# A change to a kernel

A Trainium2 kernel in Tile. Each change is traced through the code before it is run; then its result is given, and at the end why.

## The inputs

The reference program's inputs, by name, type and shape:

~~~text
x: float32 [4, 512, 32, 32]
L0_conv_w_q: float32 [512, 512]
L0_conv_w_k: float32 [512, 512]
L0_conv_w_v: float32 [512, 512]
L0_conv_w_head: float32 [8, 8]
L0_conv_in_gamma: float32 [8]
L0_conv_in_beta: float32 [8]
L0_conv_w_proj: float32 [512, 512]
L0_conv_b_proj: float32 [512]
L1_conv_q_params: float32 [2, 9]
L1_conv_fc_w: float32 [512, 9]
L1_conv_fc_b: float32 [512]
L2_conv_Wq: float32 [512, 512]
L2_conv_bq: float32 [512]
L2_conv_Wkv: float32 [1024, 512]
L2_conv_bkv: float32 [1024]
L2_conv_Wp: float32 [512, 512]
L2_conv_bp: float32 [512]
L3_conv_mempool: float32 [2048, 512]
~~~

## The kernel

This version passes the check below. Parts that the changes do not touch are left out, as marked.

~~~python
import math
from contextlib import ExitStack
import concourse.bass as bass
import concourse.tile as tile
from concourse import mybir
from concourse.masks import make_identity
from concourse._compat import with_exitstack
F32 = mybir.dt.float32
AF = mybir.ActivationFunctionType
ALU = mybir.AluOpType
AX = mybir.AxisListType
PSUM = bass.MemoryType.PSUM
P = 128
B = 4
C = 512
T = 1024
KC = C // P
TC = T // P
NB = 512
NH = 8
HD = C // NH
GSZ = C // 32
QB = 2
NQ = 9
NL = 2
NI = 2048
IC = NI // P
TOPK = 8
# ... lines 29 to 36 stand in the diff
    nc = tc.nc
    out_v = out.rearrange("b (k p) h w -> b p k (h w)", p=P)
    x_v = a["x"].rearrange("b (k p) h w -> b p k (h w)", p=P)
    const = ctx.enter_context(tc.tile_pool(name="const", bufs=1))
    small = ctx.enter_context(tc.tile_pool(name="small", bufs=4))
    stage = ctx.enter_context(ExitStack())
# ... lines 43 to 49 stand in the diff
    def small_ps(name):
        return ps_s.tile([P, 2 * NB], F32, tag="sc", name=name)
    def chan(src, name):
        t = const.tile([P, KC], F32, tag=name, name=name)
        nc.scalar.dma_start(out=t, in_=src)
        return t
    whp = const.tile([P, NH], F32, tag="whp", name="whp")
# ... lines 57 to 60 left out
    gamma = const.tile([P, NH], F32, tag="gamma", name="gamma")
    nc.scalar.dma_start(out=gamma, in_=a["in_gamma"].partition_broadcast(P))
    beta = const.tile([P, NH], F32, tag="beta", name="beta")
# ... lines 64 to 69 left out
    fcw = const.tile([NQ, C], F32, tag="fcw", name="fcw")
    nc.scalar.dma_start(out=fcw, in_=a["fc_w"])
    qpar = const.tile([B, NL * NQ], F32, tag="qpar", name="qpar")
    nc.scalar.dma_start(out=qpar, in_=a["q_params"].partition_broadcast(B))
    ident = const.tile([P, P], F32, tag="ident", name="ident")
    make_identity(nc, ident)
    ones = const.tile([P, P], F32, tag="ones", name="ones")
    nc.gpsimd.memset(ones, 1.0)
    mhalf = const.tile([P, NH], F32, tag="mhalf", name="mhalf")
    nc.gpsimd.memset(mhalf, -0.5)
    gavg = const.tile([P, P], F32, tag="gavg", name="gavg")
    nc.gpsimd.memset(gavg, 1.0 / GSZ)
    gavg_v = gavg.rearrange("p (g i) -> p g i", i=GSZ)
    nc.gpsimd.affine_select(
        out=gavg_v, in_=gavg_v, compare_op=ALU.is_ge, fill=0.0, base=0,
        pattern=[[-GSZ, P // GSZ], [0, GSZ]], channel_multiplier=1,
    )
    nc.gpsimd.affine_select(
        out=gavg_v, in_=gavg_v, compare_op=ALU.is_ge, fill=0.0, base=GSZ - 1,
        pattern=[[GSZ, P // GSZ], [0, GSZ]], channel_multiplier=-1,
    )
    NQ16 = P // NH
    wmix = const.tile([P, NH, NQ16], F32, tag="wmix", name="wmix")
    nc.gpsimd.memset(wmix, SCALE)
    nc.gpsimd.affine_select(
        out=wmix, in_=wmix, compare_op=ALU.is_ge, fill=0.0, base=0,
        pattern=[[0, NH], [-NH, NQ16]], channel_multiplier=1,
    )
    nc.gpsimd.affine_select(
        out=wmix, in_=wmix, compare_op=ALU.is_ge, fill=0.0, base=NH - 1,
# ... lines 100 to 106 stand in the diff
        )
    def group_coeffs_parts(mean, var, tag):
        ps = small_ps(f"gps_{tag}")
# ... lines 110 to 125 left out
    def group_coeffs(mean, var, tag):
        parts = group_coeffs_parts(mean, var, tag)
        next(parts)
        return next(parts)
    def project(w, src, name, evacuate):
        for m in range(KC):
# ... lines 132 to 138 stand in the diff
                    ))
            evacuate(m, ps)
    def project_tokens(w, src, name, evacuate):
        for t in range(0, TC, 2):
# ... lines 143 to 149 stand in the diff
            evacuate(t, ps)
    ycols = const.tile([P, KC, B], F32, tag="ycols", name="ycols")
    l1 = {}
    dram = ctx.enter_context(tc.tile_pool(name="dram", bufs=1, space=bass.MemoryType.DRAM))
    x1 = [dram.tile([P, KC, T], F32, tag=f"x1_{b}", name=f"x1_{b}") for b in range(B)]
    x2 = [dram.tile([P, KC, T], F32, tag=f"x2_{b}", name=f"x2_{b}") for b in range(B)]
    TB = 2 * P
    UNITS = [(j, c) for j in range(TC) for c in range(T // TB)]
# ... lines 158 to 163 stand in the diff
            return w
        def prepare(b):
            I = img[b]
# ... lines 167 to 173 left out
            for k in range(KC):
                st = small.tile([P, 2, 6], F32, tag="bnst", name=f"st_a{b}_{k}")
                for i in range(2):
                    nc.vector.bn_stats(st[:, i, :], xn[:, k, i * NB:(i + 1) * NB])
                nc.vector.bn_aggr(mv[:, k, :], st.rearrange("p i s -> p (i s)"))
                yield
            parts = group_coeffs_parts(mv[:, :, 0], mv[:, :, 1], f"a{b}")
            next(parts)
            yield
            gm, rstd, dm = next(parts)
# ... lines 184 to 191 left out
        def take_q(b):
            I = img[b]
            q = I["q"] = apool.tile([P, KC, T], F32, tag="q", name=f"q0_{b}")
            project(I["w_q"], I["xn"], f"q0_{b}",
                    lambda m, ps: nc.scalar.copy(q[:, m, :], ps))
# ... lines 197 to 201 left out
        def take_v(b):
            I = img[b]
            v = I["v"] = apool.tile([P, TC, C], F32, tag="v", name=f"v0_{b}")
            wv0 = I["w_v"]
            project_tokens(wv0, I["xn"], f"v0_{b}",
                           lambda t, ps: nc.scalar.copy(v[:, t:t + 2, :], ps))
# ... lines 208 to 214 stand in the diff
            vsum = small.tile([P, KC, 2], F32, tag="vsum", name=f"vsum{b}")
            for half in range(2):
                for par in range(2):
                    nc.vector.tensor_scalar_mul(
                        vsum[half * HD:(half + 1) * HD, :, par],
                        vps[par * HD:(par + 1) * HD, 0:KC], float(T),
# ... lines 221 to 223 left out
        def scores(b, u):
# ... lines 225 to 228 left out
            s2 = apool.tile([P, NH, TB], F32, tag="s2", bufs=2, name=f"s2_{nm}")
            for i in range(2):
# ... lines 231 to 237 stand in the diff
                            start=True, stop=True,
# ... lines 239 to 247 stand in the diff
                        nc.sync.dma_start(out=s2[h::NH], in_=ss[:, r, 2 * i + m, :])
            img[b][u] = s2
        def mix(b, u):
            j, c = u
            I = img[b]
            s2 = I.pop(u)
            evs = []
            for t in range(TB // P):
                nm = f"{b}_{j}_{c * (TB // P) + t}"
                e = apool.tile([P, NH, NH, NQ16], F32, tag="e", bufs=4, name=f"e_{nm}")
# ... lines 258 to 271 stand in the diff
                I["es", j] = apool.tile([P, NH, P], F32, tag="es", bufs=2, name=f"es_{b}_{j}")
                I["es2", j] = apool.tile([P, NH, P], F32, tag="es2", bufs=2, name=f"es2_{b}_{j}")
            es, es2 = I["es", j], I["es2", j]
# ... lines 275 to 288 stand in the diff
            finish(b)
            if c == 0:
                I["pv", j] = ps_m.tile([P, KC, P], F32, tag="mm", name=f"pv_{b}_{j}")
            pv = I["pv", j]
            for t, ev in enumerate(I.pop(("e", u))):
                tt = c * (TB // P) + t
# ... lines 295 to 301 stand in the diff
                            skip_group_check=True,
                        ))
            if c == T // TB - 1:
                I["due"] = j
        def finish(b):
            I = img[b]
            j = I.pop("due", None)
# ... lines 309 to 311 left out
            if j == 0:
                I["o"] = apool.tile([P, KC, T], F32, tag="o", name=f"o0_{b}")
                I["st"] = small.tile([P, KC, TC], F32, tag="inst", bufs=2, name=f"inst_{b}")
            o, st = I["o"], I["st"]
            sm = apool.tile([P, 2, KC, P], F32, tag="sm", bufs=2, name=f"sm_{nm}")
# ... lines 317 to 352 stand in the diff
            red = small.tile([P, KC], F32, tag="red", name=f"red_{b}")
            nc.vector.tensor_reduce(red, I["st"], AX.X, ALU.add)
            ssq = small.tile([P, KC, 2], F32, tag="ssq", name=f"ssq_{b}")
            for half in range(2):
                for r in range(2):
                    nc.vector.tensor_copy(
                        ssq[half * HD:(half + 1) * HD, :, r], red[r * HD:(r + 1) * HD]
# ... lines 360 to 368 left out
            nc.vector.scalar_tensor_tensor(bb, al, -1.0 / T, beta, ALU.mult, ALU.add)
            nc.vector.tensor_mul(bb, bb, I["vsum"])
            for g in range(NH):
                og = o[:, :, g * P:(g + 1) * P]
                nc.vector.tensor_scalar(
                    og, og, al[:, g:g + 1], bb[:, g:g + 1], ALU.mult, ALU.add
                )
        def put_out(b):
            I = img[b]
            mv1 = const.tile([P, 2, KC], F32, tag=f"mv1_{b}", name=f"mv1_{b}")
            mv = small.tile([P, KC, 2], F32, tag="mv", name=f"mv_b{b}")
# ... lines 380 to 386 stand in the diff
                    )
                    nc.sync.dma_start(out=x1[b][:, m, n * NB:(n + 1) * NB], in_=xr)
                    nc.vector.bn_stats(st[:, n, :], xr)
                nc.vector.bn_aggr(mv[:, m, :], st.rearrange("p i s -> p (i s)"))
# ... lines 391 to 394 left out
        def gate_input(b):
            mv1 = l1[b]
            gm, rstd, dm = group_coeffs(mv1[:, 0, :], mv1[:, 1, :], f"b{b}")
            gc1 = const.tile([P, 2, KC], F32, tag=f"gc1_{b}", name=f"gc1_{b}")
# ... lines 399 to 402 left out
        for _ in prepare(0):
# ... lines 404 to 407 left out
        for b in range(B):
            ahead = prepare(b + 1) if b + 1 < B else iter(())
            for s, u in enumerate(UNITS):
# ... lines 411 to 424 left out
            apply(b, UNITS[-2])
            if b + 1 < B:
# ... lines 427 to 432 stand in the diff
            put_out(b)
        gate_input(B - 1)
    D = 1 << NQ
    TWO_PI = 2.0 * math.pi
    gate = const.tile([P, KC, B], F32, tag="gate", name="gate")
    with tc.tile_pool(name="circ", bufs=2) as cp:
# ... lines 439 to 441 left out
        nc.vector.tensor_scalar(ang[:, 1, :], qpar, 0.5, math.pi / 2, ALU.mult, ALU.add)
# ... lines 443 to 448 left out
        nc.vector.scalar_tensor_tensor(ang, turns, -hi, ang, ALU.mult, ALU.add)
        nc.vector.scalar_tensor_tensor(ang, turns, hi - TWO_PI, ang, ALU.mult, ALU.add)
# ... lines 451 to 455 left out
        for k in range(KC):
            nc.tensor.transpose(yps[0:B, k * P:(k + 1) * P], ycols[:, k, :], ident)
# ... lines 458 to 462 left out
        nc.vector.tensor_reduce(nrm, sq, AX.X, ALU.add)
# ... lines 464 to 467 left out
        for l in range(NL):
            for qb in range(NQ):
# ... lines 470 to 476 left out
                if qb == 0:
# ... lines 478 to 483 left out
                    nc.vector.scalar_tensor_tensor(
                        new_v[:, 1], old_v[:, 1], c_, ss_v[:, 0], ALU.mult, ALU.add
                    )
                else:
# ... lines 488 to 491 left out
                    for c in range(2):
# ... lines 493 to 496 left out
                        nc.vector.scalar_tensor_tensor(
                            new_v[:, :, c, 1 - c], old_v[:, :, c, 1], c_, ss_v[:, :, c, 0],
                            ALU.mult, ALU.add,
# ... lines 500 to 504 left out
        for w in range(NQ):
            nc.vector.tensor_reduce(
                pw[:, w, :],
                probs.rearrange("p (hi t lo) -> p t hi lo", t=2, lo=D >> (w + 1)),
                AX.XY, ALU.add,
# ... lines 510 to 513 left out
        nc.tensor.transpose(zps[0:NQ, 0:B], zs, ident[0:B, 0:B])
# ... lines 515 to 527 left out
    for b in range(B):
        mv1, gc1 = l1[b]
        s1 = const.tile([P, KC], F32, tag=f"s1_{b}", name=f"s1_{b}")
        t1 = const.tile([P, KC], F32, tag=f"t1_{b}", name=f"t1_{b}")
        nc.vector.tensor_mul(s1, gc1[:, 1, :], gate[:, :, b])
        nc.vector.tensor_mul(t1, gc1[:, 0, :], s1)
        nc.vector.tensor_scalar_mul(t1, t1, -1.0)
        nc.vector.tensor_scalar_add(s1, s1, 1.0)
        mv2 = const.tile([P, 2, KC], F32, tag=f"mv2_{b}", name=f"mv2_{b}")
        nc.vector.tensor_mul(mv2[:, 0, :], mv1[:, 0, :], s1)
        nc.vector.tensor_add(mv2[:, 0, :], mv2[:, 0, :], t1)
        nc.vector.tensor_mul(mv2[:, 1, :], mv1[:, 1, :], s1)
        nc.vector.tensor_mul(mv2[:, 1, :], mv2[:, 1, :], s1)
        l2[b] = (mv2, s1, t1)
# ... lines 542 to 544 left out
    ps_s = stage.enter_context(tc.tile_pool(name="ps_s2", bufs=3, space=PSUM))
    ps_m = stage.enter_context(tc.tile_pool(name="ps_m2", bufs=2, space=PSUM))
    UNITS = [(m, n, t) for m in range(KC) for n in range(T // NB) for t in range(0, TC, 2)]
    with ExitStack() as lctx:
        apool = lctx.enter_context(tc.tile_pool(name="attn2", bufs=1))
# ... lines 550 to 560 left out
        def prepare2(b):
            I = img[b]
            mv2, s1, t1 = l2[b]
# ... lines 564 to 567 left out
            parts = group_coeffs_parts(mv2[:, 0, :], mv2[:, 1, :], f"c{b}")
            next(parts)
            yield
            gm, rstd, _ = next(parts)
# ... lines 572 to 575 left out
            nc.vector.tensor_sub(ta, t1, gm)
            nc.vector.tensor_mul(ta, ta, rstd)
            tb = I["tb"] = small.tile([P, KC], F32, tag="tb", name=f"tb_{b}")
            nc.vector.tensor_add(tb, t1, bp2)
            for k in range(KC):
                nc.vector.tensor_scalar(
                    xn[:, k, :], xn[:, k, :], sa[:, k:k + 1], ta[:, k:k + 1],
                    ALU.mult, ALU.add,
                )
                yield
        def take_q2(b):
            q = img[b]["q"] = apool.tile([P, KC, T], F32, tag="q", name=f"q2_{b}")
            project(wts["Wq"], img[b]["xn"], f"q2_{b}", lambda m, ps: nc.vector.tensor_scalar(
                q[:, m, :], ps, bq2[:, m:m + 1], SCALE, ALU.add, ALU.mult))
# ... lines 590 to 593 left out
        def take_v2(b):
            v = img[b]["v"] = apool.tile([P, TC, C], F32, tag="v", name=f"v2_{b}")
            project_tokens(wts["Wv"], img[b]["xn"], f"v2_{b}", lambda t, ps: nc.vector.tensor_add(
                v[:, t:t + 2, :], ps, bv2.rearrange("p c -> p () c").to_broadcast([P, 2, C])))
        def scores2(b, u):
            m, n, t0 = u
            I = img[b]
            nm = f"c{b}_{m}_{n}"
            es = []
# ... lines 603 to 609 stand in the diff
                        start=True, stop=True,
                    ))
                e = apool.tile([P, 2, NB], F32, tag="e", bufs=6, name=f"e_{nm}_{t}")
                nc.scalar.activation(e, sc, AF.Exp)
# ... lines 614 to 622 left out
        def apply2(b, u):
# ... lines 624 to 626 left out
            if t0 == 0:
                I["pv", m, n] = mm_tile(f"pv_c{b}_{m}_{n}")
            pv = I["pv", m, n]
            for i, e in enumerate(I.pop(("e", u))):
# ... lines 631 to 637 stand in the diff
            if t0 == TC - 2:
                I["due"] = (m, n)
        def finish2(b):
            I = img[b]
            due = I.pop("due", None)
# ... lines 643 to 645 left out
            nm = f"c{b}_{m}_{n}"
            if due == (0, 0):
                I["o"] = apool.tile([P, KC, T], F32, tag="o", name=f"o2_{b}")
# ... lines 649 to 655 stand in the diff
            ri = apool.tile([P, NB], F32, tag="ri", bufs=2, name=f"ri_{nm}")
# ... lines 657 to 668 stand in the diff
            mv = small.tile([P, KC, 2], F32, tag="mv", name=f"mv_d{b}")
            def add_out(m, ps):
                st = small.tile([P, 2, 6], F32, tag="bnst", name=f"st_d{b}_{m}")
                for n in range(T // NB):
                    xr = apool.tile([P, NB], F32, tag="xr", bufs=4, name=f"xr_c{b}_{m}_{n}")
                    nc.sync.dma_start(out=xr, in_=x1[b][:, m, n * NB:(n + 1) * NB])
                    nc.scalar.activation(
                        xr, xr, AF.Identity, bias=I["tb"][:, m:m + 1], scale=s1[:, m:m + 1])
                    nc.vector.tensor_add(xr, ps[:, n * NB:(n + 1) * NB], xr)
                    nc.sync.dma_start(out=x2[b][:, m, n * NB:(n + 1) * NB], in_=xr)
                    nc.vector.bn_stats(st[:, n, :], xr)
                nc.vector.bn_aggr(mv[:, m, :], st.rearrange("p i s -> p (i s)"))
            project(wts["Wp"], I["o"], f"p2_{b}", add_out)
            gc3 = const.tile([P, 2, KC], F32, tag=f"gc3_{b}", name=f"gc3_{b}")
# ... lines 683 to 691 left out
        for _ in prepare2(0):
# ... lines 693 to 696 left out
        for b in range(B):
            ahead = prepare2(b + 1) if b + 1 < B else iter(())
            for s, u in enumerate(UNITS):
# ... lines 700 to 710 left out
                take_k2(b + 1)
            finish2(b)
            if b + 1 < B:
# ... lines 714 to 726 stand in the diff
    ps_t = stage.enter_context(tc.tile_pool(name="ps_t3", bufs=2, space=PSUM))
    with ExitStack() as lctx:
        mpool = lctx.enter_context(tc.tile_pool(name="mem", bufs=1))
        xn3 = [None] * B
        def prepare3(b):
            xn = xn3[b] = mpool.tile([P, KC, T], F32, tag="xn", bufs=2, name=f"xn_d{b}")
            gc3 = l3[b][1]
            for k in range(KC):
                nc.sync.dma_start(out=xn[:, k, :], in_=x2[b][:, k, :])
            for k in range(KC):
                nc.vector.tensor_scalar(
                    xn[:, k, :], xn[:, k, :], gc3[:, 0, k:k + 1], gc3[:, 1, k:k + 1],
                    ALU.subtract, ALU.mult,
                )
        def attention(b, tt):
            nm = f"{b}_{tt}"
            att = mpool.tile([P, NI], F32, tag="att", bufs=3, name=f"att_{nm}")
            for half in range(2):
                sc = ps_s.tile([P, T], F32, tag="sc", name=f"at_{nm}_{half}")
# ... lines 746 to 752 stand in the diff
                        ))
                nc.scalar.copy(att[:, half * T:(half + 1) * T], sc)
            return att
# ... lines 756 to 794 stand in the diff
        for k in range(KC):
            m_ = mpool.tile([P, NI], F32, tag=f"memT{k}", name=f"memT{k}")
# ... lines 797 to 813 stand in the diff
    out_v = out.rearrange("b (k p) h w -> b p k (h w)", p=P)
    x_v = a["x"].rearrange("b (k p) h w -> b p k (h w)", p=P)
    const = ctx.enter_context(tc.tile_pool(name="const", bufs=1))
    xpool = ctx.enter_context(tc.tile_pool(name="xpool", bufs=1))
    wpool = ctx.enter_context(tc.tile_pool(name="wpool", bufs=1))
    small = ctx.enter_context(tc.tile_pool(name="small", bufs=4))
    ps_s = ctx.enter_context(tc.tile_pool(name="ps_s", bufs=2, space=PSUM))
    ps_t = ctx.enter_context(tc.tile_pool(name="ps_t", bufs=2, space=PSUM))
    ps_m = ctx.enter_context(tc.tile_pool(name="ps_m", bufs=2, space=PSUM))
# ... lines 823 to 827 left out
    def load_w(slot, src, name):
        w = wpool.tile([P, KC, C], F32, tag=f"w{slot}", name=name)
        nc.sync.dma_start(out=w, in_=src)
# ... lines 831 to 836 left out
    def chan(src, name):
        t = const.tile([P, KC], F32, tag=name, name=name)
        nc.scalar.dma_start(out=t, in_=src)
        return t
    whx = const.tile([P, KC, NH], F32, tag="whx", name="whx")
    for half in range(2):
        nc.scalar.dma_start(
            out=whx[half * HD:(half + 1) * HD],
            in_=a["w_head"][half].partition_broadcast(HD),
        )
    gamma = const.tile([P, NH], F32, tag="gamma", name="gamma")
    nc.scalar.dma_start(out=gamma, in_=a["in_gamma"].partition_broadcast(P))
    beta = const.tile([P, NH], F32, tag="beta", name="beta")
# ... lines 850 to 855 left out
    fcw = const.tile([NQ, C], F32, tag="fcw", name="fcw")
    nc.scalar.dma_start(out=fcw, in_=a["fc_w"])
    qpar = const.tile([B, NL * NQ], F32, tag="qpar", name="qpar")
    nc.scalar.dma_start(out=qpar, in_=a["q_params"].partition_broadcast(B))
    bv2 = const.tile([P, C], F32, tag="bv2", name="bv2")
# ... lines 861 to 864 left out
    ident = const.tile([P, P], F32, tag="ident", name="ident")
    make_identity(nc, ident)
    ones = const.tile([P, P], F32, tag="ones", name="ones")
    nc.gpsimd.memset(ones, 1.0)
    mhalf = const.tile([P, NH], F32, tag="mhalf", name="mhalf")
    nc.gpsimd.memset(mhalf, -0.5)
    gavg = const.tile([P, P], F32, tag="gavg", name="gavg")
    nc.gpsimd.memset(gavg, 1.0 / GSZ)
    gavg_v = gavg.rearrange("p (g i) -> p g i", i=GSZ)
    nc.gpsimd.affine_select(
        out=gavg_v, in_=gavg_v, compare_op=ALU.is_ge, fill=0.0, base=0,
        pattern=[[-GSZ, P // GSZ], [0, GSZ]], channel_multiplier=1,
    )
    nc.gpsimd.affine_select(
        out=gavg_v, in_=gavg_v, compare_op=ALU.is_ge, fill=0.0, base=GSZ - 1,
# ... lines 880 to 882 left out
    def rsqrt(dst, src):
        nc.gpsimd.tensor_tensor(
            dst, src, mhalf[:dst.shape[0], :dst.shape[1]], ALU.pow
        )
    def channel_stats(b, tag):
        mv = small.tile([P, KC, 2], F32, tag="mv", name=f"mv_{tag}{b}")
        for k in range(KC):
            st = small.tile([P, 2, 6], F32, tag="bnst", name=f"st_{tag}{b}_{k}")
            for i in range(2):
                nc.vector.bn_stats(st[:, i, :], xs[b][:, k, i * NB:(i + 1) * NB])
            nc.vector.bn_aggr(mv[:, k, :], st.rearrange("p i s -> p (i s)"))
        return mv[:, :, 0], mv[:, :, 1]
    def group_coeffs(mean, var, tag):
        ps = mm_tile(f"gps_{tag}")
# ... lines 897 to 919 left out
    def project(w, src, name, evacuate):
        for m in range(KC):
            for n in range(T // NB):
                ps = mm_tile(f"{name}_{m}_{n}")
                for k in range(KC):
                    nc.tensor.matmul(
                        ps, w[:, k, m * P:(m + 1) * P], src[:, k, n * NB:(n + 1) * NB],
# ... lines 927 to 929 left out
    def project_tokens(w, src, name, evacuate):
        for t in range(TC):
            ps = mm_tile(f"{name}_{t}")
            for k in range(KC):
                nc.tensor.matmul(
                    ps, src[:, k, t * P:(t + 1) * P], w[:, k, :],
# ... lines 936 to 938 left out
    def softmax_rows(apool, sc, name):
        nmx = small.tile([P, 1], F32, tag="nmx", name=f"nmx_{name}")
        nc.vector.tensor_reduce(nmx, sc, AX.X, ALU.max, negate=True)
        pr = apool.tile([P, T], F32, tag="pr", bufs=3, name=f"pr_{name}")
        rs = small.tile([P, 1], F32, tag="rs", name=f"rs_{name}")
        nc.scalar.activation(pr, sc, AF.Exp, bias=nmx, scale=1.0, accum_out=rs)
        ri = small.tile([P, 1], F32, tag="ri", name=f"ri_{name}")
        nc.vector.reciprocal(ri, rs)
        nc.vector.tensor_scalar_mul(pr, pr, ri)
        return pr, rs, ri
    def transpose_probs(pr, pT, j, name):
        for h in range(T // NB):
            tp = ps_t.tile([P, NB // P, P], F32, tag="tp", name=f"tp_{name}_{h}")
            for c in range(NB // P):
                t = h * (NB // P) + c
                nc.tensor.transpose(tp[:, c, :], pr[:, t * P:(t + 1) * P], ident)
            dst = pT[:, h * (NB // P):(h + 1) * (NB // P), j * P:(j + 1) * P]
            if h == 0:
                nc.vector.tensor_copy(dst, tp)
            else:
                nc.scalar.copy(dst, tp)
    def values(v, pT, h, name):
        ps = mm_tile(f"pv_{name}")
        for t in range(TC):
            nc.tensor.matmul(
                ps[0:HD, 0:QB * P], v[:, t, h * HD:(h + 1) * HD], pT[:, t, :],
                start=(t == 0), stop=(t == TC - 1),
# ... lines 966 to 975 left out
    ycols = const.tile([P, KC, B], F32, tag="ycols", name="ycols")
    l1 = {}
    with ExitStack() as lctx:
        apool = lctx.enter_context(tc.tile_pool(name="attn0", bufs=1))
        for b in range(B):
# ... lines 981 to 987 left out
            v = apool.tile([P, TC, C], F32, tag="v", name=f"v0_{b}")
            project(wq0, xn, f"q0_{b}",
                    lambda m, n, ps: nc.scalar.copy(q[:, m, n * NB:(n + 1) * NB], ps))
            project(wk0, xn, f"k0_{b}",
                    lambda m, n, ps: nc.vector.tensor_copy(k_[:, m, n * NB:(n + 1) * NB], ps))
            project_tokens(wv0, xn, f"v0_{b}",
                           lambda t, ps: nc.scalar.copy(v[:, t, :], ps))
# ... lines 995 to 1002 left out
            for half in range(2):
                for par in range(2):
                    nc.vector.tensor_scalar_mul(
                        vsum[half * HD:(half + 1) * HD, :, par],
                        vps[par * HD:(par + 1) * HD, 0:KC], float(T),
# ... lines 1008 to 1010 left out
            st = {}
            def scores(u):
                g, qt = u
                nm = f"{b}_{g}_{qt}"
                if qt == 0:
                    st[g] = small.tile([P, 2, TC], F32, tag="inst", name=f"inst_{b}_{g}")
# ... lines 1017 to 1021 left out
                sc = ps_s.tile([P, T], F32, tag="sc", name=f"sc_{nm}")
                for n in range(T // NB):
                    for k in range(KC):
                        nc.tensor.matmul(
                            sc[:, n * NB:(n + 1) * NB], qg[:, k, :],
# ... lines 1027 to 1029 left out
                pr, rs, ri = softmax_rows(apool, sc, nm)
                nc.gpsimd.tensor_mul(st[g][:, 0, qt:qt + 1], rs, ri)
                junk = apool.tile([P, T], F32, tag="junk", name=f"junk_{nm}")
                nc.scalar.activation(
                    junk, pr, AF.Square, accum_out=st[g][:, 1, qt:qt + 1]
# ... lines 1035 to 1037 left out
            def attend(u, pr):
# ... lines 1039 to 1041 left out
                if j == 0:
                    blocks[0] = apool.tile(
                        [P, TC, QB * P], F32, tag="pT", bufs=2, name=f"pT_{nm}"
# ... lines 1045 to 1052 left out
                src = ps[0:HD, 0:QB * P].rearrange(
                    "p (i kc par) -> p par kc i", kc=KC, par=2
                )
                nc.vector.tensor_copy(o[0:HD, :, c0:c0 + w], src[:, 0])
                nc.scalar.copy(o[HD:P, :, c0:c0 + w], src[:, 1])
                if qt == TC - 1:
                    instance_norm(g)
            def instance_norm(g):
                nm = f"{b}_{g}"
                s = small.tile([P, 2], F32, tag="ins", name=f"ins_{nm}")
                nc.vector.tensor_reduce(s, st[g], AX.X, ALU.add)
# ... lines 1064 to 1107 left out
    with tc.tile_pool(name="circ", bufs=2) as cp:
# ... lines 1109 to 1197 left out
    for b in range(B):
        mv1, gc1 = l1[b]
        s1 = small.tile([P, KC], F32, tag="s1", name=f"s1_{b}")
        t1 = small.tile([P, KC], F32, tag="t1", name=f"t1_{b}")
# ... lines 1202 to 1217 left out
    with ExitStack() as lctx:
        apool = lctx.enter_context(tc.tile_pool(name="attn2", bufs=1))
        for b in range(B):
# ... lines 1221 to 1233 left out
            def scores(u):
# ... lines 1235 to 1237 left out
                sc = ps_s.tile([P, T], F32, tag="sc", name=f"sc_{nm}")
# ... lines 1239 to 1280 left out
    with ExitStack() as lctx:
        mpool = lctx.enter_context(tc.tile_pool(name="mem", bufs=1))
# ... lines 1283 to 1289 left out
        for b in range(B):
            xn = normalize(mpool, b, l3[b][:, 0, :], l3[b][:, 1, :], "d")
            def pick(tt):
                nm = f"{b}_{tt}"
                att = mpool.tile([P, NI], F32, tag="att", bufs=2, name=f"att_{nm}")
                for half in range(2):
                    sc = ps_s.tile([P, T], F32, tag="sc", name=f"at_{nm}_{half}")
# ... lines 1297 to 1305 left out
                top = small.tile([P, TOPK], F32, tag="top", name=f"top_{nm}")
# ... lines 1307 to 1309 left out
                nmx = small.tile([P, 1], F32, tag="nmx", name=f"tmx_{nm}")
                nc.vector.tensor_scalar_mul(nmx, top[:, 0:1], -1.0)
                et = small.tile([P, TOPK], F32, tag="et", name=f"et_{nm}")
                rs = small.tile([P, 1], F32, tag="rs", name=f"trs_{nm}")
                nc.scalar.activation(et, top, AF.Exp, bias=nmx, scale=1.0, accum_out=rs)
                ri = small.tile([P, 1], F32, tag="ri", name=f"tri_{nm}")
# ... lines 1316 to 1323 left out
            def read(tt, sp):
                nm = f"{b}_{tt}"
                j = tt % QB
                if j == 0:
                    blocks[0] = mpool.tile([P, IC, QB * P], F32, tag="spT", name=f"spT_{nm}")
                spT = blocks[0]
                for h in range(NI // NB):
                    tp = ps_t.tile([P, NB // P, P], F32, tag="tp", name=f"stp_{nm}_{h}")
                    for c in range(NB // P):
                        i = h * (NB // P) + c
                        nc.tensor.transpose(tp[:, c, :], sp[:, i * P:(i + 1) * P], ident)
                    dst = spT[:, h * (NB // P):(h + 1) * (NB // P), j * P:(j + 1) * P]
                    if h % 2 == 0:
                        nc.vector.tensor_copy(dst, tp)
                    else:
                        nc.scalar.copy(dst, tp)
                if j < QB - 1:
                    return
                t0 = (tt // QB) * QB * P
                for m in range(KC):
                    ps = mm_tile(f"rd_{nm}_{m}")
                    for i in range(IC):
                        nc.tensor.matmul(
                            ps[:, 0:QB * P], mem[:, i, m * P:(m + 1) * P], spT[:, i, :],
                            start=(i == 0), stop=(i == IC - 1),
                        )
                    xb = xs[b][:, m, t0:t0 + QB * P]
                    nc.vector.tensor_add(xb, ps[:, 0:QB * P], xb)
                nc.sync.dma_start(
                    out=out_v[b, :, :, t0:t0 + QB * P], in_=xs[b][:, :, t0:t0 + QB * P]
                )
            run_pipelined(range(TC), pick, read)
@with_exitstack
def net_kernel(ctx: ExitStack, tc: tile.TileContext, a: dict, out: bass.AP):
    with tc.tile_pool(name="keep", bufs=1) as keep:
        flag = keep.tile([1, 1], mybir.dt.int32, tag="flag", name="flag")
# ... lines 1360 to 1411 left out
~~~

## The check

Each version is built for the chip and then run in the instruction-level simulator with its race detector on. The run must end, and the outputs must be finite and agree with the reference within bounds. A version can fail by a data race, a semaphore race, a deadlock, NaN or inf, wrong values, a read of memory that it has not written, or a refusal by the build. The simulator fills memory that was never written with NaN and refuses most reads of bytes that still belong to an earlier tile. Tile gives a tile its slot at its first write; tiles of one tag take their slots in the order in which the code first writes them, while other ready work may be reordered; a deadlock over slots is found when the kernel is built.

## Change 1, to the kernel above

~~~diff
--- before.py
+++ after.py
@@ -29,8 +29,7 @@
 GN_EPS = 1e-5
 IN_EPS = 1e-5
 SCALE = HD ** -0.5
-R0_LO, R0_HI = 1e-18, 1e12
-R_LO, R_HI = 1e-30, 1e24
+R_LO, R_HI = 1e-18, 1e12
 TAKEN = -3.0e38
 @with_exitstack
 def fast_net(ctx: ExitStack, tc: tile.TileContext, a: dict, out: bass.AP, flag: bass.AP):
@@ -43,7 +42,7 @@
     ps_s = stage.enter_context(tc.tile_pool(name="ps_s", bufs=2, space=PSUM))
     ps_t = stage.enter_context(tc.tile_pool(name="ps_t", bufs=2, space=PSUM))
     ps_m = stage.enter_context(tc.tile_pool(name="ps_m", bufs=2, space=PSUM))
-    def pe(ins):
+    def pin(ins):
         return tc.keep_in_program_order(ins)
     def mm_tile(name):
         return ps_m.tile([P, NB], F32, tag="mm", name=name)
@@ -100,7 +99,7 @@
         pattern=[[0, NH], [NH, NQ16]], channel_multiplier=-1,
     )
     nc.vector.tensor_mul(wmix, wmix, whp.rearrange("p g -> p g ()").to_broadcast([P, NH, NQ16]))
-    counts = const.tile([P, 4 * B * TC], F32, tag="counts", name="counts")
+    seen = const.tile([P, NB], F32, tag="seen", name="seen")
     def rsqrt(dst, src):
         nc.gpsimd.tensor_tensor(
             dst, src, mhalf[:dst.shape[0], :dst.shape[1]], ALU.pow
@@ -132,7 +131,7 @@
             ps = ps_s.tile([P, T], F32, tag="sc", name=f"{name}_{m}")
             for n in range(T // NB):
                 for k in range(KC):
-                    pe(nc.tensor.matmul(
+                    pin(nc.tensor.matmul(
                         ps[:, n * NB:(n + 1) * NB],
                         w[:, k, m * P:(m + 1) * P], src[:, k, n * NB:(n + 1) * NB],
                         start=(k == 0), stop=(k == KC - 1),
@@ -143,7 +142,7 @@
             ps = ps_s.tile([P, 2, C], F32, tag="sc", name=f"{name}_{t}")
             for i in range(2):
                 for k in range(KC):
-                    pe(nc.tensor.matmul(
+                    pin(nc.tensor.matmul(
                         ps[:, i, :], src[:, k, (t + i) * P:(t + i + 1) * P], w[:, k, :],
                         start=(k == 0), stop=(k == KC - 1),
                     ))
@@ -158,6 +157,10 @@
     with ExitStack() as lctx:
         apool = lctx.enter_context(tc.tile_pool(name="attn0", bufs=1))
         img = [dict() for _ in range(B)]
+        waiting = []
+        def later(n):
+            for _ in range(min(n, len(waiting))):
+                waiting.pop(0)()
         def load_w0(key, name):
             w = apool.tile([P, KC, C], F32, tag="w", bufs=3, name=name)
             nc.sync.dma_start(out=w, in_=a[key])
@@ -208,7 +211,7 @@
             vps = mm_tile(f"vs_{b}")
             for m in range(KC):
                 for k in range(KC):
-                    pe(nc.tensor.matmul(
+                    pin(nc.tensor.matmul(
                         vps[:, m:m + 1], wv0[:, k, m * P:(m + 1) * P], I["ybar"][:, k:k + 1],
                         start=(k == 0), stop=(k == KC - 1),
                     ))
@@ -231,7 +234,7 @@
                 sc = ps_s.tile([P, 2, 2, TB], F32, tag="sc", name=f"sc_{nm}_{i}")
                 for m in range(2):
                     for r in range(2):
-                        pe(nc.tensor.matmul(
+                        pin(nc.tensor.matmul(
                             sc[:, r, m, :],
                             q[r * HD:(r + 1) * HD, 2 * i + m, j * P:(j + 1) * P],
                             k_[r * HD:(r + 1) * HD, 2 * i + m, c * TB:(c + 1) * TB],
@@ -239,9 +242,9 @@
                         ))
                 dst = ss[:, :, 2 * i:2 * i + 2, :]
                 if i == 0:
-                    nc.vector.tensor_copy(dst, sc)
+                    pin(nc.vector.tensor_copy(dst, sc))
                 else:
-                    nc.scalar.copy(dst, sc)
+                    pin(nc.scalar.copy(dst, sc))
                 for m in range(2):
                     for r in range(2):
                         h = r * KC + 2 * i + m
@@ -258,14 +261,14 @@
                 for half in range(2):
                     mx = ps_t.tile([P, NB // P, NH, NQ16], F32, tag="tp", name=f"mx_{nm}_{half}")
                     for i in range(NB // P):
-                        pe(nc.tensor.matmul(
+                        pin(nc.tensor.matmul(
                             mx[:, i], s2[:, half * (NB // P) + i, t * P:(t + 1) * P], wmix,
                             start=True, stop=True,
                         ))
-                    nc.scalar.activation(
+                    pin(nc.scalar.activation(
                         e[:, :, half * (NB // P):(half + 1) * (NB // P), :],
                         mx.rearrange("p i g q -> p g i q"), AF.Exp,
-                    )
+                    ))
                 evs.append(e.rearrange("p g i q -> p g (i q)"))
             I["e", u] = evs
             if c == 0:
@@ -275,14 +278,15 @@
             e2s = []
             for t, ev in enumerate(evs):
                 e2 = apool.tile([P, NH, P], F32, tag="e2", bufs=2, name=f"e2_{b}_{j}_{c}_{t}")
-                nc.scalar.activation(e2, ev, AF.Square)
+                pin(nc.scalar.activation(e2, ev, AF.Square))
                 e2s.append(e2)
+            later(1)
             for eng, s, parts in ((nc.vector, es, evs), (nc.gpsimd, es2, e2s)):
                 if c == 0:
-                    eng.tensor_add(s, parts[0], parts[1])
+                    pin(eng.tensor_add(s, parts[0], parts[1]))
                 else:
-                    eng.tensor_add(s, s, parts[0])
-                    eng.tensor_add(s, s, parts[1])
+                    pin(eng.tensor_add(s, s, parts[0]))
+                    pin(eng.tensor_add(s, s, parts[1]))
         def apply(b, u):
             j, c = u
             I = img[b]
@@ -295,7 +299,7 @@
                 for gp in range(KC):
                     for r in range(2):
                         g = 2 * gp + r
-                        pe(nc.tensor.matmul(
+                        pin(nc.tensor.matmul(
                             pv[r * HD:(r + 1) * HD, gp, :],
                             I["v"][:, tt, g * HD:(g + 1) * HD], ev[:, g, :],
                             start=(tt == 0 and gp == 0), stop=(tt == TC - 1),
@@ -317,36 +321,36 @@
             for i, src in enumerate((I.pop(("es", j)), I.pop(("es2", j)))):
                 ps = ps_t.tile([P, KC, P], F32, tag="tp", name=f"sum_{nm}_{i}")
                 for r in range(2):
-                    pe(nc.tensor.matmul(
+                    pin(nc.tensor.matmul(
                         ps[r * HD:(r + 1) * HD], ones[:, 0:HD],
                         src.rearrange("p (gp r) q -> p r gp q", r=2)[:, r],
                         start=True, stop=True,
                     ))
-                nc.scalar.copy(sm[:, i], ps)
+                pin(nc.scalar.copy(sm[:, i], ps))
             ri = sm[:, 0]
-            nc.vector.reciprocal(ri, ri)
             pv = I.pop(("pv", j))
-            for r in range(2):
-                src = pv[r * HD:(r + 1) * HD].rearrange(
-                    "p gp (kc par q) -> p par gp kc q", kc=KC, par=2)
-                rv = ri[r * HD:(r + 1) * HD].rearrange(
-                    "p gp (kc par q) -> p par gp kc q", kc=KC, par=2)
-                for par in range(2):
-                    dst = o[par * HD:(par + 1) * HD].rearrange(
-                        "p kc (gp r i) -> p r gp kc i", r=2, i=P
-                    )[:, r, :, :, j * NQ16:(j + 1) * NQ16]
-                    nc.vector.tensor_mul(dst, src[:, par], rv[:, par])
-            i = b * TC + j
-            w = apool.tile([P, KC, P], F32, tag="t1", bufs=2, name=f"seen_{nm}")
-            for n, (bound, op) in enumerate(((R0_LO, ALU.is_ge), (R0_HI, ALU.is_le))):
-                nc.vector.tensor_scalar(
-                    w, ri, bound, None, op, ALU.add,
-                    accum_out=counts[:, 2 * i + n:2 * i + n + 1],
-                )
             t1 = apool.tile([P, KC, P], F32, tag="t1", bufs=2, name=f"t1_{nm}")
-            nc.gpsimd.tensor_mul(t1, sm[:, 1], ri)
-            nc.gpsimd.tensor_mul(t1, t1, ri)
-            nc.vector.tensor_reduce(st[:, :, j], t1, AX.X, ALU.add)
+            def invert():
+                pin(nc.vector.reciprocal(ri, ri))
+                for r in range(2):
+                    i = 2 * (b * TC + j) + r
+                    nc.sync.dma_start(out=seen[i:i + 1, :], in_=ri[r * HD:r * HD + 1])
+                pin(nc.gpsimd.tensor_mul(t1, sm[:, 1], ri))
+                pin(nc.gpsimd.tensor_mul(t1, t1, ri))
+            def scale():
+                for r in range(2):
+                    src = pv[r * HD:(r + 1) * HD].rearrange(
+                        "p gp (kc par q) -> p par gp kc q", kc=KC, par=2)
+                    rv = ri[r * HD:(r + 1) * HD].rearrange(
+                        "p gp (kc par q) -> p par gp kc q", kc=KC, par=2)
+                    for par in range(2):
+                        dst = o[par * HD:(par + 1) * HD].rearrange(
+                            "p kc (gp r i) -> p r gp kc i", r=2, i=P
+                        )[:, r, :, :, j * NQ16:(j + 1) * NQ16]
+                        pin(nc.vector.tensor_mul(dst, src[:, par], rv[:, par]))
+            def square_sums():
+                pin(nc.vector.tensor_reduce(st[:, :, j], t1, AX.X, ALU.add))
+            waiting.extend((invert, scale, square_sums))
         def instance_norm(b):
             I = img[b]
             o = I["o"]
@@ -380,7 +384,7 @@
             def add_out(m, ps):
                 st = small.tile([P, 2, 6], F32, tag="bnst", name=f"st_b{b}_{m}")
                 for n in range(T // NB):
-                    xr = apool.tile([P, NB], F32, tag="xr", bufs=4, name=f"xr_{b}_{m}_{n}")
+                    xr = apool.tile([P, NB], F32, tag="xr", bufs=3, name=f"xr_{b}_{m}_{n}")
                     nc.sync.dma_start(out=xr, in_=x_v[b, :, m, n * NB:(n + 1) * NB])
                     nc.vector.scalar_tensor_tensor(
                         xr, ps[:, n * NB:(n + 1) * NB], bproj[:, m:m + 1], xr, ALU.add, ALU.add
@@ -427,6 +431,7 @@
                 take_k(b + 1)
             apply(b, UNITS[-1])
             finish(b)
+            later(3)
             instance_norm(b)
             if b + 1 < B:
                 take_v(b + 1)
@@ -603,7 +608,7 @@
             for t in range(t0, t0 + 2):
                 sc = ps_s.tile([P, 2, NB], F32, tag="sc", name=f"sc_{nm}_{t}")
                 for r in range(2):
-                    pe(nc.tensor.matmul(
+                    pin(nc.tensor.matmul(
                         sc[:, r, :],
                         I["k"][r * HD:(r + 1) * HD, m, t * P:(t + 1) * P],
                         I["q"][r * HD:(r + 1) * HD, m, n * NB:(n + 1) * NB],
@@ -631,7 +636,7 @@
                 t = t0 + i
                 for r in range(2):
                     h = 2 * m + r
-                    pe(nc.tensor.matmul(
+                    pin(nc.tensor.matmul(
                         pv[r * HD:(r + 1) * HD, :], I["v"][:, t, h * HD:(h + 1) * HD],
                         e[:, r, :], start=(t == 0), stop=(t == TC - 1),
                     ))
@@ -649,7 +654,7 @@
             es, pv = I.pop(("es", m, n)), I.pop(("pv", m, n))
             rsp = ps_s.tile([P, 2, NB], F32, tag="sc", name=f"rs_{nm}")[:, 0, :]
             for r in range(2):
-                pe(nc.tensor.matmul(
+                pin(nc.tensor.matmul(
                     rsp[r * HD:(r + 1) * HD, :], ones[:, 0:HD], es[:, r, :],
                     start=True, stop=True,
                 ))
@@ -657,12 +662,9 @@
             nc.scalar.copy(ri, rsp)
             nc.vector.reciprocal(ri, ri)
             nc.vector.tensor_mul(I["o"][:, m, n * NB:(n + 1) * NB], pv, ri)
-            i = 2 * B * TC + 2 * ((b * KC + m) * (T // NB) + n)
-            seen = apool.tile([P, NB], F32, tag="seen", bufs=2, name=f"seen_{nm}")
-            for w, (bound, op) in enumerate(((R_LO, ALU.is_ge), (R_HI, ALU.is_le))):
-                nc.vector.tensor_scalar(
-                    seen, ri, bound, None, op, ALU.add, accum_out=counts[:, i + w:i + w + 1]
-                )
+            for r in range(2):
+                i = 2 * (B * TC + (b * KC + m) * (T // NB) + n) + r
+                nc.sync.dma_start(out=seen[i:i + 1, :], in_=ri[r * HD:r * HD + 1])
         def put_out2(b):
             I = img[b]
             s1 = l2[b][1]
@@ -714,13 +716,17 @@
                 take_v2(b + 1)
             put_out2(b)
         norm3(B - 1)
+    counts = small.tile([P, 2], F32, tag="counts", name="counts")
+    passed = small.tile([P, NB], F32, tag="passed", bufs=1, name="passed")
+    for i, (bound, op) in enumerate(((R_LO, ALU.is_ge), (R_HI, ALU.is_le))):
+        nc.vector.tensor_scalar(
+            passed, seen, bound, None, op, ALU.add, accum_out=counts[:, i:i + 1]
+        )
     tot = small.tile([P, 1], F32, tag="tot", name="tot")
     nc.vector.tensor_reduce(tot, counts, AX.X, ALU.add)
     tps = mm_tile("tot")
     nc.tensor.matmul(tps[:, 0:1], ones, tot, start=True, stop=True)
-    nc.vector.tensor_scalar(
-        flag, tps[0:1, 0:1], float(P * NB * 4 * B * TC), None, ALU.not_equal
-    )
+    nc.vector.tensor_scalar(flag, tps[0:1, 0:1], float(2 * P * NB), None, ALU.not_equal)
     stage.close()
     stage = ctx.enter_context(ExitStack())
     ps_s = stage.enter_context(tc.tile_pool(name="ps_s3", bufs=3, space=PSUM))
@@ -746,7 +752,7 @@
                 for n in range(T // NB):
                     i0 = half * T + n * NB
                     for k in range(KC):
-                        pe(nc.tensor.matmul(
+                        pin(nc.tensor.matmul(
                             sc[:, n * NB:(n + 1) * NB],
                             xn3[b][:, k, tt * P:(tt + 1) * P], memT[k][:, i0:i0 + NB],
                             start=(k == 0), stop=(k == KC - 1),
@@ -756,39 +762,42 @@
         def pick(b, tt, att):
             nm = f"{b}_{tt}"
             top = small.tile([P, TOPK], F32, tag="top", name=f"top_{nm}")
-            nc.vector.max(top, att)
+            pin(nc.vector.max(top, att))
             ix = small.tile([P, TOPK], mybir.dt.uint32, tag="ix", name=f"ix_{nm}")
-            nc.vector.max_index(ix, top, att)
+            pin(nc.vector.max_index(ix, top, att))
             got = mpool.tile([P, TOPK, C], F32, tag="got", bufs=3, name=f"got_{nm}")
             for i in range(TOPK):
-                nc.gpsimd.indirect_dma_start(
+                pin(nc.gpsimd.indirect_dma_start(
                     out=got[:, i, :], out_offset=None, in_=a["mem"],
                     in_offset=bass.IndirectOffsetOnAxis(ap=ix[:, i:i + 1], axis=0),
-                )
+                ))
             nmx = small.tile([P, 1], F32, tag="nmx", name=f"tmx_{nm}")
-            nc.vector.tensor_scalar_mul(nmx, top[:, 0:1], -1.0)
+            pin(nc.vector.tensor_scalar_mul(nmx, top[:, 0:1], -1.0))
             et = small.tile([P, TOPK], F32, tag="et", name=f"et_{nm}")
             rs = small.tile([P, 1], F32, tag="rs", name=f"trs_{nm}")
             nc.scalar.activation(et, top, AF.Exp, bias=nmx, scale=1.0, accum_out=rs)
-            ri = small.tile([P, 1], F32, tag="ri", name=f"tri_{nm}")
-            nc.vector.reciprocal(ri, rs)
-            nc.vector.tensor_scalar_mul(et, et, ri)
             xr = mpool.tile([P, KC, P], F32, tag="xr", bufs=4, name=f"xr_d{nm}")
             nc.sync.dma_start(out=xr, in_=x2[b][:, :, tt * P:(tt + 1) * P])
-            return got, et, xr
+            return got, et, rs, xr
         def read(b, tt, picked):
-            got, et, xr = picked
+            got, et, rs, xr = picked
             nm = f"{b}_{tt}"
+            ri = small.tile([P, 1], F32, tag="ri", name=f"tri_{nm}")
+            pin(nc.vector.reciprocal(ri, rs))
+            pin(nc.vector.tensor_scalar_mul(et, et, ri))
             acc = mpool.tile([P, C], F32, tag="acc", bufs=2, name=f"acc_{nm}")
-            nc.vector.tensor_scalar_mul(acc, got[:, 0, :], et[:, 0:1])
+            pin(nc.vector.tensor_scalar_mul(acc, got[:, 0, :], et[:, 0:1]))
             for i in range(1, TOPK):
-                nc.vector.scalar_tensor_tensor(
+                pin(nc.vector.scalar_tensor_tensor(
                     acc, got[:, i, :], et[:, i:i + 1], acc, ALU.mult, ALU.add
-                )
+                ))
             tp = ps_t.tile([P, KC, P], F32, tag="tp", name=f"stp_{nm}")
             for m in range(KC):
-                pe(nc.tensor.transpose(tp[:, m, :], acc[:, m * P:(m + 1) * P], ident))
-            nc.vector.tensor_add(xr, tp, xr)
+                pin(nc.tensor.transpose(tp[:, m, :], acc[:, m * P:(m + 1) * P], ident))
+            return tp, xr
+        def put(b, tt, done):
+            tp, xr = done
+            pin(nc.vector.tensor_add(xr, tp, xr))
             nc.sync.dma_start(out=out_v[b, :, :, tt * P:(tt + 1) * P], in_=xr)
         prepare3(0)
         memT = []
@@ -797,17 +806,19 @@
             nc.sync.dma_start(out=m_, in_=a["memT"][k * P:(k + 1) * P, :])
             memT.append(m_)
         tiles = [(b, tt) for b in range(B) for tt in range(TC)]
-        atts, picks = {}, {}
-        for s in range(len(tiles) + 2):
+        atts, picks, sums = {}, {}, {}
+        for s in range(len(tiles) + 3):
             if s < len(tiles):
                 b, tt = tiles[s]
-                if tt == 2 and b + 1 < B:
-                    prepare3(b + 1)
                 atts[s] = attention(b, tt)
             if 0 <= s - 1 < len(tiles):
                 picks[s - 1] = pick(*tiles[s - 1], atts.pop(s - 1))
-            if s >= 2:
-                read(*tiles[s - 2], picks.pop(s - 2))
+            if s >= 3:
+                put(*tiles[s - 3], sums.pop(s - 3))
+            if 0 <= s - 2 < len(tiles):
+                sums[s - 2] = read(*tiles[s - 2], picks.pop(s - 2))
+            if s < len(tiles) and tt == 2 and b + 1 < B:
+                prepare3(b + 1)
 @with_exitstack
 def general_net(ctx: ExitStack, tc: tile.TileContext, a: dict, out: bass.AP):
     nc = tc.nc
~~~

### Trace

1. The diff, hunk by hunk.
 - One bound pair, `R_LO, R_HI = 1e-18, 1e12`, replaces two.
 - `pe` becomes `pin`, which now also covers DVE, ACT and Pool instructions.
 - `counts` in `const` becomes `seen` [128, 512].
 - `waiting` and `later(n)` are new. `mix` gains `later(1)`, and the tail gains `later(3)`.
 - `finish` queues `invert`, `scale` and `square_sums`. These touch tags `sm`, `t1`, `inst` and PSUM tag `mm`.
 - Layer 0 `xr` goes from 4 to 3 buffers.
 - `finish2` sends rows to `seen` by DMA.
 - The flag is counted once, from `seen`, through new `counts` and `passed` tiles.
 - The memory stage splits `read` into `read` and `put`, moves the reciprocal, and moves `prepare3` to the end of the step.

2. Rows of `seen`. Layer 0 uses `2 * (b * TC + j) + r`, which is 0 for the first trip and 2*31+1 = 63 for the last. Layer 2 uses `2 * (B * TC + (b * KC + m) * (T // NB) + n) + r`, which starts at 64 and ends at 2*(32+31)+1 = 127. All 128 rows are written once before the two `tensor_scalar` reads.

3. Is the DMA from `ri[r * HD:r * HD + 1]`, [1, 4, 128], into [1, 512] legal? Both sides hold 512 elements. The existing `nc.sync.dma_start(out=s2[h::NH], in_=ss[:, r, 2 * i + m, :])` likewise pairs [16, 8, 256] with [128, 256]. The source is SBUF in both new places (`sm`, and `ri` from `apool`), so no DMA touches PSUM.

4. Does one row stand for 64? `ones[:, 0:HD]` makes all 64 output partitions of a half equal, so yes. The expected total is two bounds times 128*512 = 131072, which equals `2 * P * NB` and is exact in fp32. A narrower bound in layer 2 can only send the run to the general path, so it is not itself a wrong value.

5. Closures in `finish`. `j`, `b`, `o`, `st`, `ri`, `pv`, `sm` and `t1` are locals of one call, and each call makes its own. `i` and `src` inside the closures are their own locals. Late binding does no harm.

6. Slots in a middle trip. `finish` for j runs in `apply(b, (j+1, 0))`. The next `finish` is four units later, with four `mix` calls between, and three closures drain in those. `pv` of j and `pv` of j+1 fill the two `mm` slots. `pv` of j+2 is written after `scale` of j, so the PSUM wait is met. `sm` and `t1` at two buffers are likewise enough. In `t1`, the removed `w` even frees a use.

7. Last trip: is `waiting` empty when `instance_norm(b)` is called? `UNITS` has 32 entries, and (7, 0) is number 28. `apply` of 28 calls `finish` for j = 6, which queues three entries. The loop lines 411 to 424 are left out, so the number of later `mix` calls has to come from the printed tail. There, `apply(b, UNITS[-2])` is followed only by the `if` with `take_k`, then `apply(b, UNITS[-1])`, with no `mix` between. `mix` of unit 31 therefore stands before `apply` of unit 30.

8. With the same distance in the loop, `mix` of 29 stands before `apply` of 28. Only `mix` 30 and `mix` 31 then follow. Their two `later(1)` calls take `invert` and `scale` of j = 6, and `square_sums` of j = 6 stays. `apply` of 31 has c = 3 and sets `due` to 7. The explicit `finish(b)` queues three more, giving four entries.

9. `later(3)` pops from the front: `square_sums` of 6, `invert` of 7, `scale` of 7. `square_sums` of 7 remains. `instance_norm(b)` then does `nc.vector.tensor_reduce(red, I["st"], AX.X, ALU.add)` over all eight columns, while `st[:, :, 7]` has no writer yet in program order. Tile orders recorded accesses and cannot order a read behind a write that the code issues afterwards.

10. Would another order save it? If the loop applied 28 before mixing 29, three pops would follow and `later(3)` would be exact. The printed tail speaks against that order but does not exclude it, because the loop is unseen. No other `later` call is among the changed lines.

11. Consequence for image 0. The `inst` tile is fresh, so column 7 holds the fill. The reduction reads four never-written values per partition, and `red`, `ssq` and `al` turn NaN. The stray closure would run in the first mix of image 1, too late. No deadlock arises: `scale` of 6 has run, so `pv` of 6 frees its bank for `vps` in `take_v(b + 1)`.

12. Memory stage. At step s, `pick` makes item s-1, `put` ends s-3, and `read` serves s-2. `put` is issued before the next `tp` is written, so two `tp` slots hold. `xr` has three live of four, and `got` fits three. `rs` and `et` pass to `read` one step later, within four buffers. `xn` for b+1 is prepared at tt = 2, after the last attention of b-1, and is first read at tt = 0 of b+1. At s = 32 to 34 the guard `s < len(tiles)` stops `prepare3`.

13. Engine rules. The new Pool operands, `sm` and `t1`, are SBUF; the Trainium skill's PSUM page denies PSUM to GpSimd, and none is touched there. `scale` keeps one PSUM input, `src`, beside SBUF `rv`, as that page demands of a VectorE instruction. The space total cannot be formed. `const` gains 1.5 KiB and `passed` adds 2 KiB, while layer 0 `xr` gives back 2 KiB.

14. Weighing. The one serious fault is the drain at the tail: four queued pieces against `later(3)`. If the loop keeps the order that the tail shows, this is certain on every schedule and met in image 0. The forecast is a read of the unwritten `st[:, :, 7]`, seen as NaN right after. The doubt is the unseen loop order, under which the count could be three and the version would pass.

Verdict before the run: it reads memory that it has not written, or goes out of bounds (chance of passing: 36 in 100).

### Result

The version read memory that it had not written, or went out of bounds.

~~~text
RuntimeError: Attempt to read data for sbuf tensor inst_0_762 (id: 87) accessed memory that's partially uninitialized
~~~

## Trying a fix

Steps 7 to 9 found it: `inst_0_762` is image 0's `inst` tile, and "partially uninitialized" fits column 7. Likely four closures wait where `later(3)` runs, so the last `square_sums` stays queued. The drain must empty the queue, whatever the unseen loop order.

~~~diff
--- before.py
+++ after.py
@@ -432,5 +432,5 @@
             apply(b, UNITS[-1])
             finish(b)
-            later(3)
+            later(len(waiting))
             instance_norm(b)
             if b + 1 < B:
~~~

Every queued closure now runs before `instance_norm(b)`, so all eight columns of `st` have a writer in program order, and none is left over for the next image or after the last. No tile or slot is added, and `scale` of 7 still precedes `take_v(b + 1)`. The remaining risk is a fault hidden behind the first, in the `seen` rows, the narrower layer 2 bounds or the split memory stage; nothing printed shows one. Chance of passing: 88 in 100.

The patched version passed the check.

The patched version passed, which confirms that the refused read came from work left in `waiting`; it was not run on a chip. The patch cures the fault: it adds no order beyond what the reduction over all columns needs, and gives up no part of the change. The count of four still rests on the left-out loop lines, since a pass shows only that emptying the queue suffices.

## Why change 1 failed

The deciding rule is that Tile cannot make a read wait for a write that the code issues after it; it comes from how Tile records accesses in program order. Before the change, `finish` wrote its column of `st` on the spot, so every column had its writer before `instance_norm(b)`. A chip would be harmed: the reduction would use whatever bytes lie there and omit the last sum. Not run on a chip.

The trace in hindsight. The forecast of an unwritten read was right, and steps 7 to 9 decided it. Steps 8 and 9 rested on the left-out loop lines, read from the printed tail; step 10 marked that doubt, and the runs settle that at least one write stayed queued, though not the exact count. Step 11's "turn NaN" and step 14's "seen as NaN right after" are false: the message reports the refused read itself, with no NaN computed. Step 13 calls the Pool operands `sm` and `t1` new, but `finish` had the same two Pool multiplies before the change. The patched version, with one line changed, shows that the rest of the change passes the check in the simulator, and settles nothing about the chip.

To carry over. When a change defers writes into a queue, check that every write that a read needs is drained before the code issues that read. Where a fixed number is drained, count the entries that wait there, including those left over from the previous trip.
